# A change to a kernel

A Trainium2 kernel in raw Bass. Each change is traced through the code before it is run; then its result is given, and at the end why.

## The inputs

From the reference program:

~~~python
kernel_name = 'mk_conv_seq_d1_conv_nchw16_fcec8b'
_drawn_inputs = setup_inputs
def setup_inputs(seed: int = 0):
    np.random.seed(seed)
    _w = jnp.asarray
    def _rec_inputs():
        import jax
        import jax.numpy as jnp
        _gk = jax.random.key(seed)
        x = -0.003879 + 1.002 * jax.random.normal(jax.random.fold_in(_gk, 1), (1, 16, 88, 88), jnp.float32)
        return x
    x = _rec_inputs()
    def _L0_conv_setup():
        import jax, jax.numpy as jnp
        import numpy as np
        NMEM, NSEQ, C, WF, HF = (30, 16, 256, 22, 22)
        WL, HL = (88, 88)
        ALPHA = 20.0
        def _bilinear(x, size):
            return jax.image.resize(x, x.shape[:-2] + tuple(size), method='bilinear', antialias=False)
        key = jax.random.key(seed)
        k1, k2, k3, k4 = jax.random.split(key, 4)
        return {'test_scores': jax.random.normal(k1, (1, NSEQ, WL, HL), jnp.float32), 'train_labels': jax.random.uniform(k2, (NMEM, NSEQ, WL, HL), jnp.float32), 'test_feat': jax.random.normal(k3, (1, NSEQ, C, WF, HF), jnp.float32), 'train_feats': jax.random.normal(k4, (NMEM, NSEQ, C, WF, HF), jnp.float32), 'softmax_temp': jnp.full((1,), 50.0, jnp.float32)}
    _L0_conv_all = _L0_conv_setup()
    _L0_conv_in = {k: v for k, v in _L0_conv_all.items() if k in ('train_labels', 'test_feat', 'train_feats', 'softmax_temp', )}
    del _L0_conv_all
    return {
        "x": x,
        "L0_conv_train_labels": _L0_conv_in["train_labels"],
        "L0_conv_test_feat": _L0_conv_in["test_feat"],
        "L0_conv_train_feats": _L0_conv_in["train_feats"],
        "L0_conv_softmax_temp": _L0_conv_in["softmax_temp"],
    }
def setup_inputs(seed=0):
    import zlib
    import numpy as np
    out = dict(_drawn_inputs(seed))
    spreads = {}
    factors = {'L0_conv_train_labels': 6.938, 'L0_conv_test_feat': 6.713, 'L0_conv_train_feats': 6.945}
    for name, (base, spread) in spreads.items():
        noise = np.random.default_rng([zlib.crc32(name.encode()), seed]).standard_normal(out[name].shape)
        drawn = base * np.exp(spread * noise) if base else spread * noise
        out[name] = jnp.asarray(drawn.astype(out[name].dtype))
    for name, factor in factors.items():
        out[name] = (out[name] * factor).astype(out[name].dtype)
    return out
~~~

## The kernel

This version passes the check below.

~~~python
from contextlib import ExitStack
import concourse.bass as bass
from concourse import mybir
ALU = mybir.AluOpType
ACT = mybir.ActivationFunctionType
AX = mybir.AxisListType
F32 = mybir.dt.float32
F32R = mybir.dt.float32r
BF16 = mybir.dt.bfloat16
I32 = mybir.dt.int32
P = 128
NMEM, NSEQ, C, WF, HF = 30, 16, 256, 22, 22
WL, HL = 88, 88
PIX = WF * HF
CC = C // P
JT = 4
JP = PIX // JT
U = 6
BODIES = NMEM // U
PAIRS = NMEM * NSEQ
TWO = 2 * NMEM
SLOT = NMEM + 1
NCOL = NSEQ * SLOT
RAW = 20
SUM = 10
RK = 4
LAB = 4
TSC = 3
PART = 3
BANKS = 6
SQUARE = 16
SCALE = 3
ROUND = 2
SPREAD = 4
LABELS = 2
FIN = 5
STEPS = 3
RSQ = 2 + 3 * STEPS
MAGIC = 0x5F3759DF
LIMIT = 64.0
ALPHA = 20.0
GX = HF + 1
UPS = 4
ROUND_DONE = 64
MAPS_DONE = 160
MIX = 9
def upsampling():
    import numpy as np
    up = np.zeros((5, WF, 3, WL), np.float32)
    for o in range(WL):
        at = (o + 0.5) * WF / WL - 0.5
        lo = int(np.floor(at))
        f = at - lo
        y0, y1 = max(lo, 0), min(lo + 1, WF - 1)
        if y0 == y1:
            up[0, y0, 0, o], up[1, y0, 1, o], up[0, y0, 2, o] = 1.0, 2.0, 1.0
        else:
            up[0, y0, 0, o], up[0, y1, 0, o], up[2, y0, 0, o] = (1 - f) ** 2, f * f, 2 * f * (1 - f)
            up[1, y0, 1, o], up[1, y1, 1, o] = 2 * (1 - f) ** 2, 2 * f * f
            up[3, y0, 1, o] = up[4, y0, 1, o] = 2 * f * (1 - f)
            up[0, y0, 2, o], up[0, y1, 2, o] = 1 - f, f
    return up.reshape(5 * WF, 3 * WL)
def along():
    import numpy as np
    w = np.zeros((5, GX, UPS), np.float32)
    for x in range(GX):
        for k in range(UPS):
            h = (k + 0.5) / UPS
            h = 1.0 if x == 0 else 0.0 if x == GX - 1 else h
            w[:, x, k] = ((1 - h) ** 2 / (NMEM - 1), h * h / (NMEM - 1), h * (1 - h) / (NMEM - 1), 1 - h, h)
    return w.reshape(1, 5 * GX * UPS)
def build(nc, x, labels, test_feat, train_feats, temp, c_up, c_along, out):
    with ExitStack() as ctx:
        def sb(name, shape, dt=F32):
            return ctx.enter_context(nc.sbuf_tensor(name, shape, dt))
        def sem(name):
            return ctx.enter_context(nc.semaphore(name))
        raw_all = sb("raw_all", [P, RAW, CC, PIX])
        raw = [raw_all[:, s] for s in range(RAW)]
        sq_all = sb("sq_all", [P, 2, CC, PIX])
        sq = [sq_all[:, s] for s in range(2)]
        sumsq = sb("sumsq", [P, SUM, PIX])
        rkb = [sb(f"rkb{s}", [P, PIX]) for s in range(RK)]
        tsc_all = sb("tsc_all", [P, TSC, CC, PIX])
        tsc = [tsc_all[:, s] for s in range(TSC)]
        hi_all = sb("hi_all", [P, PART * CC * PIX], F32R)
        lo_all = sb("lo_all", [P, PART * CC * PIX], F32R)
        hi, lo = ([part[:, s * CC * PIX:(s + 1) * CC * PIX].rearrange("p (c k) -> p c k", c=CC) for s in range(PART)]
                  for part in (hi_all, lo_all))
        te_both = sb("te_both", [P, 2, CC, PIX])
        te_raw, te_sc = te_both[:, 0], te_both[:, 1]
        te_ss = sb("te_ss", [P, PIX])
        te_rkb = sb("te_rkb", [P, PIX])
        te_hi = sb("te_hi", [P, 2 * CC * PIX], F32R)
        te_lo = sb("te_lo", [P, 2 * CC * PIX], F32R)
        first6 = sb("first6", [P, 32])
        first7 = sb("first7", [P, 32])
        hots = sb("hots", [P, 64])
        root_r = sb("root_r", [P, JP])
        rk_rows = sb("rk_rows", [P, JP])
        rkd = nc.dram_tensor("rkd", (2, 7, PIX), F32, kind="Internal").ap()
        lab_rows = sb("lab_rows", [60, PIX])
        lab_down = sb("lab_down", [60, PIX // 2])
        labb = [sb(f"labb{s}", [JP, PIX]) for s in range(LAB)]
        labd = nc.dram_tensor("labd", (2, NMEM, PIX), F32, kind="Internal").ap()
        junk = [sb(f"junk{t}", [JP, PIX], BF16) for t in range(JT)]
        den = sb("den", [JP, 2, JT * NMEM])
        num = sb("num", [JP, 2, JT * NMEM])
        rden = sb("rden", [JP, JT * NMEM])
        quot = sb("quot", [JP, JT, SLOT])
        dsum = sb("dsum", [JP, JT])
        tops = sb("tops", [JP, JT])
        lows = sb("lows", [JP, JT])
        tempc = sb("tempc", [P, 1])
        bias = sb("bias", [P, 1])
        hot = sb("hot", [1, 1], I32)
        GP = 5 * WF
        quotd = nc.dram_tensor("quotd", (2, PIX, SLOT), F32, kind="Internal").ap()
        one = sb("one", [GP, HF, SLOT])
        other = sb("other", [GP, HF, SLOT])
        prods = sb("prods", [GP, HF, NMEM])
        gram = sb("gram", [GP, HF])
        up = sb("up", [GP, 3, WL])
        ways = sb("ways", [WL, 5, GX * UPS])
        lines = sb("lines", [WL, 3, HF + 2])
        terms = sb("terms", [WL, 5, GX * UPS])
        both = sb("both", [WL, GX * UPS])
        spreads = sb("spreads", [WL, GX * UPS])
        means = sb("means", [WL, GX * UPS])
        ones = sb("ones", [WL, GX * UPS])
        inverse = sb("inverse", [WL, HL])
        certain = sb("certain", [WL, HL])
        xin = sb("xin", [WL, HL])
        blend = sb("blend", [WL, HL])
        psum = [ctx.enter_context(nc.psum_tensor(f"banks{h}", [P, 4, 512], F32)) for h in range(2)]
        s_bank = [psum[b // 4][0:JP, b % 4, 0:PIX] for b in range(BANKS)]
        n_bank = psum[1][:, 2]
        line_bank = psum[1][0:WL, 3, 0:3 * HF].rearrange("p (k x) -> p k x", k=3)
        te_bank = psum[1][:, 3, 0:PIX]
        n_sum, n_y, n_z = (n_bank[:, k * P:k * P + JP] for k in range(3))
        const_in, lab_in, te_in, x_in = sem("const_in"), sem("lab_in"), sem("te_in"), sem("x_in")
        tr_in = [sem(f"tr_in{s}") for s in range(RAW)]
        rk_out, labd_out, te_rkb_in, quot_out, maps_in = (sem(k) for k in ("rk_out", "labd_out", "te_rkb_in", "quot_out", "maps_in"))
        rkb_in = [sem(f"rkb_in{s}") for s in range(RK)]
        labb_in = [sem(f"labb_in{s}") for s in range(LAB)]
        inited = sem("inited")
        squared, added, normed, root, mulled, rounded, rest = (
            sem(k) for k in ("squared", "added", "normed", "root", "mulled", "rounded", "rest"))
        te_squared, te_added, te_heated, te_scaled, te_rounded, te_ready = (
            sem(k) for k in ("te_squared", "te_added", "te_heated", "te_scaled", "te_rounded", "te_ready"))
        scored, exped, summed = sem("scored"), sem("exped"), sem("summed")
        lab_sum, divided = sem("lab_sum"), sem("divided")
        hot_ready, maxed, lowered = sem("hot_ready"), sem("maxed"), sem("lowered")
        paired, summed_up, lined, evened, mixed, inverted, certified, blended = (
            sem(k) for k in ("paired", "summed_up", "lined", "evened", "mixed", "inverted", "certified", "blended"))
        out_done = sem("out_done")
        SCORED0, SUMMED0, DIVIDED0 = 2 * JT, BANKS, FIN
        tr_v = train_feats.rearrange("m n (p c) h w -> m n p c (h w)", c=CC)
        te_v = test_feat.rearrange("o n (p c) h w -> (o n) p c (h w)", c=CC)
        lab_v = labels.rearrange("m n (h y r) x -> n h m y r x", h=2, r=UPS)
        def lab_of(region):
            return region[0:60].rearrange("p (y r x) -> p y r x", y=WF // 2, r=2)
        lab_first = lab_of(raw_all[:, RAW - 2:RAW].rearrange("p u c k -> p (u c k)"))
        lab_later = lab_of(te_both[:, :, :, :].rearrange("p u c k -> p (u c k)"))
        def slots():
            for s in range(TWO):
                yield s, s // NMEM, s % NMEM // U, s % U
        def either(eng, sequences):
            eng.wait_ge(hot_ready, 1)
            is_hot = eng.value_load(hot[0:1, 0:1], min_val=0, max_val=1)
            with eng.If(is_hot == 0):
                sequences(guarded=False)
            with eng.Else():
                sequences(guarded=True)
        block = ctx.enter_context(nc.Block())
        @block.sync
        def _(sp):
            def load(s, m, n):
                sp.dma_start(raw[s % RAW], tr_v[m, n]).then_inc(tr_in[s % RAW], 16)
            def labels_of(region, n):
                for h in range(2):
                    sp.dma_start(region[30 * h:30 * h + NMEM], lab_v[n, h, :, :, 1:3, :]).then_inc(lab_in, 16)
            def keep_labels(n, par):
                sp.wait_ge(lab_sum, n * 2 + 2)
                for h in range(2):
                    sp.dma_start(labd[par, :, h * (PIX // 2):(h + 1) * (PIX // 2)],
                                 lab_down[30 * h:30 * h + NMEM, :]).then_inc(labd_out, 16)
            def keep_roots(b, par, n_rows):
                sp.wait_ge(root, b * RSQ + RSQ)
                for g in range(4):
                    sp.dma_start(rkd[par, 0:n_rows, g * JP:(g + 1) * JP], rk_rows[32 * g:32 * g + n_rows, :]).then_inc(rk_out, 16)
            def spread(s, b):
                sp.dma_start(rkb[s % RK][:, :], rkd[b % 2, s % U:s % U + 1, :].broadcast_to((P, PIX))).then_inc(rkb_in[s % RK], 16)
            def spread_test(b):
                sp.dma_start(te_rkb[:, :], rkd[b % 2, 6:7, :].broadcast_to((P, PIX))).then_inc(te_rkb_in, 16)
            def spread_labels(s, par):
                sp.dma_start(labb[s % LAB][:, :],
                             labd[par, s % NMEM:s % NMEM + 1, :].broadcast_to((JP, PIX))).then_inc(labb_in[s % LAB], 16)
            def keep_quotients(n, par):
                sp.wait_ge(divided, n * FIN + (DIVIDED0 + FIN))
                for t in range(JT):
                    sp.dma_start(quotd[par, t * JP:(t + 1) * JP, :], quot[:, t, :]).then_inc(quot_out, 16)
            def neighbours(par, kind):
                whole = quotd[par].rearrange("(y x) m -> y x m", y=WF)
                at = kind * WF
                if kind == 4:
                    sp.dma_start(one[at:at + WF, 0:HF - 1, :], whole[:, 1:HF, :]).then_inc(maps_in, 16)
                else:
                    sp.dma_start(one[at:at + WF, :, :], whole).then_inc(maps_in, 16)
                dx, dy = ((0, 0), (1, 0), (0, 1), (1, 1), (0, 1))[kind]
                sp.dma_start(other[at:at + WF - dy, 0:HF - dx, :], whole[dy:WF, dx:HF, :]).then_inc(maps_in, 16)
            def load_scores(n):
                sp.wait_ge(blended, n * 2 + 2)
                sp.dma_start(xin[:, :], x[0, (n + (NSEQ - 1)) % NSEQ]).then_inc(x_in, 16)
            def keep_result(n):
                sp.wait_ge(blended, n * 2 + 4)
                sp.dma_start(out[0, (n + (NSEQ - 1)) % NSEQ], blend[:, :]).then_inc(out_done, 16)
            for done, many in ((quot_out, ROUND_DONE), (maps_in, MAPS_DONE), (x_in, 16), (out_done, 16)):
                sp.sem_inc(done, many)
            sp.dma_start(tempc[:, :], temp.rearrange("(o t) -> o t", o=1).broadcast_to((P, 1))).then_inc(const_in, 16)
            sp.dma_start(te_raw, te_v[0]).then_inc(te_in, 16)
            sp.dma_start(up[:, :, :], c_up.rearrange("p (k y) -> p k y", k=3)).then_inc(const_in, 16)
            sp.dma_start(ways[:, :, :].rearrange("p k x -> p (k x)"), c_along.broadcast_to((WL, 5 * GX * UPS))).then_inc(const_in, 16)
            for q in range(U):
                load(q, q, 0)
            labels_of(lab_first, 0)
            for q in range(U, RAW - 2):
                load(q, q, 0)
            sp.wait_ge(lab_sum, 1)
            for q in range(RAW - 2, RAW):
                load(q, q, 0)
            keep_labels(0, 0)
            keep_roots(0, 0, 7)
            sp.wait_ge(labd_out, 32)
            for q in range(LABELS):
                spread_labels(q, 0)
            sp.wait_ge(rk_out, 64)
            spread_test(0)
            for q in range(SPREAD):
                spread(q, 0)
            with sp.Fori(0, NSEQ // 2) as n2:
                for s, par, i, u in slots():
                    q, n = n2 * TWO + s, n2 * 2 + par
                    b = s // U + 1
                    if u == 0:
                        sp.wait_ge(mulled, q + SCALE)
                        keep_roots(n2 * (TWO // U) + b, b % 2, 7 if i == 2 else U)
                    if u == U - SPREAD:
                        sp.wait_ge(rk_out, (n2 * (TWO // U) + b) * 64 + 64)
                        if i == 2:
                            spread_test(b)
                    sp.wait_ge(mulled, q + 1)
                    spread(s + SPREAD, (s + SPREAD) // U)
                    if (s + LABELS) % NMEM == 0:
                        sp.wait_ge(labd_out, n * 32 + 64)
                    sp.wait_ge(summed, q * JT + (SUMMED0 + JT * (LABELS - LAB + 1)))
                    spread_labels(s + LABELS, (s + LABELS) // NMEM % 2)
                    load(s + RAW, (s + RAW) % NMEM, (n2 * 2 + (s + RAW) // NMEM) % NSEQ)
                    if i == 0 and u == 1:
                        sp.wait_ge(te_ready, n + 1)
                        sp.dma_start(te_raw, te_v[(n + 1) % NSEQ]).then_inc(te_in, 16)
                    if i == 3 and u == 3:
                        sp.wait_ge(te_ready, n + 2)
                        labels_of(lab_later, (n + 1) % NSEQ)
                    if i == 4 and u == 2:
                        keep_labels(n + 1, 1 - par)
                    if i == 0 and u == 2:
                        keep_quotients(n, par)
                    if i == 0 and u == 4:
                        sp.wait_ge(quot_out, n * ROUND_DONE + 2 * ROUND_DONE)
                        sp.wait_ge(paired, n + 1)
                        sp.wait_ge(lined, n + 1)
                    if i == 0 and u >= 4 or i == 1 and u in (1, 3, 4):
                        neighbours(par, u - 4 if i == 0 else 2 + (1, 3, 4).index(u))
                    if i == 1 and u == 5:
                        load_scores(n)
                    if i == 4 and u == 1:
                        keep_result(n)
            load_scores(NSEQ)
            keep_quotients(NSEQ, 0)
            sp.wait_ge(quot_out, NSEQ * ROUND_DONE + 2 * ROUND_DONE)
            sp.wait_ge(paired, NSEQ + 1)
            sp.wait_ge(lined, NSEQ + 1)
            for kind in range(5):
                neighbours(0, kind)
            keep_result(NSEQ)
            for s in range(RAW):
                sp.wait_ge(tr_in[s], (PAIRS // RAW + 1) * 16)
            for q in range(PAIRS, PAIRS + SPREAD):
                sp.wait_ge(rkb_in[q % RK], (q // RK + 1) * 16)
            for q in range(PAIRS, PAIRS + LABELS):
                sp.wait_ge(labb_in[q % LAB], (q // LAB + 1) * 16)
            sp.wait_ge(out_done, (NSEQ + 2) * 16)
        @block.scalar
        def _(act):
            def square(q, s, loads):
                act.wait_ge(tr_in[s % RAW], loads * 16)
                if not isinstance(q, int) or q >= 2:
                    act.wait_ge(added, q - 1)
                act.activation(sq[s % 2], raw[s % RAW], ACT.Square).then_inc(squared, 1)
            def round_up(q, s):
                act.wait_ge(mulled, q + 1)
                if not isinstance(q, int) or q >= PART:
                    act.wait_ge(scored, q * JT + (SCORED0 - JT * (PART - 1)))
                act.copy(hi[s % PART], tsc[s % TSC]).then_inc(rounded, 1)
            def column(of, par, s, t):
                return of[:, par, t * NMEM + s % NMEM:t * NMEM + s % NMEM + 1]
            def exps(q, s, par, t, guarded):
                bank = s_bank[(s * JT + t) % BANKS]
                if guarded:
                    act.wait_ge(lowered, q * JT + (t + 1))
                    act.activation(bank, bank, ACT.Exp, bias=lows[:, t:t + 1], accum_out=column(den, par, s, t)).then_inc(exped, 1)
                else:
                    act.wait_ge(scored, q * JT + (SCORED0 + t + 1))
                    act.activation(bank, bank, ACT.Exp, accum_out=column(den, par, s, t)).then_inc(exped, 1)
            def square_test(n):
                act.wait_ge(te_in, n * 16 + 16)
                act.activation(te_sc, te_raw, ACT.Square).then_inc(te_squared, 1)
            def heat_test(n):
                act.wait_ge(evened, n + 1)
                act.wait_ge(te_rkb_in, n * 16 + 16)
                act.wait_ge(const_in, 48)
                act.activation(te_bank, te_rkb[:, :], ACT.Copy, scale=tempc[:, 0:1]).then_inc(te_heated, 1)
            def round_test(n, par):
                act.wait_ge(te_scaled, n * CC + CC)
                act.copy(te_hi[:, par * (CC * PIX):(par + 1) * (CC * PIX)], te_sc.rearrange("p c k -> p (c k)")).then_inc(te_rounded, 1)
            def even(n):
                act.wait_ge(lined, n + 2)
                act.wait_ge(mixed, n * MIX + MIX)
                act.copy(lines[:, :, 1:HF + 1], line_bank).then_inc(evened, 1)
            def certify(n):
                act.wait_ge(inverted, n + 2)
                act.wait_ge(blended, n * 2 + 2)
                act.activation(certain[:, :], inverse[:, :], ACT.Exp, scale=ALPHA, bias=bias[0:WL, 0:1]).then_inc(certified, 1)
            act.sem_inc(evened, 1)
            act.sem_inc(certified, 1)
            square_test(0)
            for q in range(SQUARE):
                square(q, q, 1)
            heat_test(0)
            round_test(0, 0)
            for q in range(ROUND):
                round_up(q, q)
            def sequences(guarded):
                with act.Fori(0, NSEQ // 2) as n2:
                    for s, par, i, u in slots():
                        q, n = n2 * TWO + s, n2 * 2 + par
                        if i == 0 and u == 0:
                            act.wait_ge(divided, n * FIN + DIVIDED0)
                        exps(q, s, par, 0, guarded)
                        square(q + SQUARE, s + SQUARE, n2 * (TWO // RAW) + ((s + SQUARE) // RAW + 1))
                        exps(q, s, par, 1, guarded)
                        exps(q, s, par, 2, guarded)
                        round_up(q + ROUND, s + ROUND)
                        exps(q, s, par, 3, guarded)
                        if i == 1 and u == 0:
                            square_test(n + 1)
                        if i == 2 and u == 3:
                            even(n)
                        if i == 2 and u == 4:
                            heat_test(n + 1)
                        if i == 2 and u == 5:
                            round_test(n + 1, 1 - par)
                        if i == 3 and u == 3:
                            certify(n)
            either(act, sequences)
            even(NSEQ)
            certify(NSEQ)
        @block.gpsimd
        def _(pool):
            pool.memset(first7[:, :], 1.0).then_inc(inited, 1)
            pool.memset(first6[:, :], 1.0).then_inc(inited, 1)
            pool.memset(hots[:, :], 0.0).then_inc(inited, 1)
            pool.memset(one[:, :, :], 0.0).then_inc(inited, 1)
            pool.memset(other[:, :, :], 0.0).then_inc(inited, 1)
            pool.memset(lines[:, :, :], 0.0).then_inc(inited, 1)
            pool.memset(ones[:, :], 1.0).then_inc(inited, 1)
            pool.wait_ge(inited, 3)
            pool.memset(first7[:, 1:7], 0.0).then_inc(inited, 1)
            pool.memset(first6[:, 1:6], 0.0).then_inc(inited, 1)
            pool.memset(hots[:, 31:32], 1.0).then_inc(inited, 1)
            pool.memset(bias[:, :], -ALPHA).then_inc(inited, 1)
            pool.memset(den[:, 1, :], 1.0).then_inc(inited, 1)
            pool.memset(num[:, 1, :], 1.0).then_inc(inited, 1)
            def add(q, s, bodies=0):
                pool.wait_ge(squared, q + 1)
                if s >= SUM:
                    pool.wait_ge(normed, bodies + ((s - SUM) // U + 1))
                pool.tensor_tensor(sumsq[:, s % SUM, :], sq[s % 2][:, 0, :], sq[s % 2][:, 1, :], ALU.add).then_inc(added, 1)
            def scale(q, s, loads):
                pool.wait_ge(rkb_in[s % RK], loads * 16)
                if not isinstance(q, int) or q >= TSC:
                    pool.wait_ge(rest, q - (TSC - 1))
                pool.tensor_tensor(tsc[s % TSC], raw[s % RAW], rkb[s % RK][:, :].rearrange("p (o k) -> p o k", o=1).broadcast_to((P, CC, PIX)),
                                  ALU.mult).then_inc(mulled, 1)
            def add_test(n):
                pool.wait_ge(te_squared, n + 1)
                pool.tensor_tensor(te_ss[:, :], te_sc[:, 0, :], te_sc[:, 1, :], ALU.add).then_inc(te_added, 1)
            def rest_test(n, par):
                pool.wait_ge(te_rounded, n + 1)
                at = slice(par * (CC * PIX), (par + 1) * (CC * PIX))
                pool.tensor_tensor(te_lo[:, at], te_sc.rearrange("p c k -> p (c k)"), te_hi[:, at].bitcast(F32),
                                   ALU.subtract).then_inc(te_ready, 1)
            def pair_up(n):
                pool.wait_ge(maps_in, n * MAPS_DONE + 2 * MAPS_DONE)
                pool.wait_ge(summed_up, n + 1)
                pool.tensor_tensor(prods[:, :, :], one[:, :, 0:NMEM], other[:, :, 0:NMEM], ALU.mult).then_inc(paired, 1)
            def phases(ap):
                return ap.rearrange("p (x k) -> p x k", k=UPS)
            def weigh(n, k):
                if k == 0:
                    pool.wait_ge(evened, n + 2)
                    pool.wait_ge(inverted, n + 1)
                    pool.wait_ge(blended, n * 2 + 2)
                line, x0 = ((0, 0), (0, 1), (1, 0), (2, 0), (2, 1))[k]
                seen = lines[:, line, x0:x0 + GX].rearrange("p (x o) -> p x o", o=1).broadcast_to((WL, GX, UPS))
                pool.tensor_tensor(phases(terms[:, k, :]), phases(ways[:, k, :]), seen, ALU.mult).then_inc(mixed, 1)
            def gather(n, k):
                done = n * MIX + MIX
                if k == 0:
                    pool.wait_ge(mixed, done + 2)
                    pool.tensor_tensor(both[:, :], terms[:, 0, :], terms[:, 1, :], ALU.add).then_inc(mixed, 1)
                elif k == 1:
                    pool.wait_ge(mixed, done + 6)
                    pool.tensor_tensor(spreads[:, :], both[:, :], terms[:, 2, :], ALU.add).then_inc(mixed, 1)
                    pool.wait_ge(mixed, done + 7)
                    pool.tensor_tensor(spreads[:, :], spreads[:, :], ones[:, :], ALU.add).then_inc(mixed, 1)
                else:
                    pool.wait_ge(mixed, done + 5)
                    pool.tensor_tensor(means[:, :], terms[:, 3, :], terms[:, 4, :], ALU.add).then_inc(mixed, 1)
            def finish(n):
                pool.wait_ge(certified, n + 2)
                pool.wait_ge(mixed, n * MIX + 2 * MIX)
                pool.tensor_tensor(certain[:, :], certain[:, :], means[:, 2:2 + HL], ALU.mult).then_inc(blended, 1)
                pool.wait_ge(blended, n * 2 + 3)
                pool.wait_ge(x_in, n * 16 + 32)
                pool.wait_ge(out_done, n * 16 + 16)
                pool.tensor_tensor(blend[:, :], certain[:, :], xin[:, :], ALU.add).then_inc(blended, 1)
            pool.wait_ge(inited, 13)
            pool.sem_inc(paired, 1)
            pool.sem_inc(mixed, MIX)
            pool.sem_inc(blended, 2)
            add_test(0)
            for q in range(SQUARE):
                add(q, q)
            for q in range(SCALE):
                scale(q, q, 1)
            rest_test(0, 0)
            with pool.Fori(0, NSEQ // 2) as n2:
                for s, par, i, u in slots():
                    q, n = n2 * TWO + s, n2 * 2 + par
                    add(q + SQUARE, s + SQUARE, n2 * (TWO // U))
                    scale(q + SCALE, s + SCALE, n2 * (TWO // RK) + ((s + SCALE) // RK + 1))
                    if i == 1 and u == 0:
                        add_test(n + 1)
                    if i == 2 and u == 0:
                        pair_up(n)
                    if i == 2 and u == 4:
                        weigh(n, 0)
                        weigh(n, 1)
                        weigh(n, 2)
                    if i == 2 and u == 5:
                        weigh(n, 3)
                        weigh(n, 4)
                        gather(n, 0)
                    if i == 3 and u == 0:
                        gather(n, 1)
                        gather(n, 2)
                    if i == 3 and u == 0:
                        rest_test(n + 1, 1 - par)
                    if i == 3 and u == 5:
                        finish(n)
            pair_up(NSEQ)
            for k in range(5):
                weigh(NSEQ, k)
            for k in range(3):
                gather(NSEQ, k)
            finish(NSEQ)
        @block.vector
        def _(dve):
            def inverse_root(b, step):
                done = b * RSQ + step
                bits = root_r[:, :].bitcast(I32)
                if step == 0:
                    dve.wait_ge(normed, b + 1)
                    dve.tensor_scalar(n_y.bitcast(I32), n_sum.bitcast(I32), 1, None, ALU.arith_shift_right).then_inc(root, 1)
                    return
                dve.wait_ge(root, done)
                if step == 1:
                    dve.tensor_scalar(bits, n_y.bitcast(I32), -1.0, float(MAGIC), ALU.mult, ALU.add).then_inc(root, 1)
                elif step % 3 == 2:
                    dve.tensor_tensor(n_y, n_sum, root_r[:, :], ALU.mult).then_inc(root, 1)
                elif step % 3 == 0:
                    dve.scalar_tensor_tensor(out=n_z, in0=n_y, scalar=-0.5, in1=root_r[:, :], op0=ALU.mult, op1=ALU.mult).then_inc(root, 1)
                else:
                    if step == RSQ - 1 and not (isinstance(b, int) and b == 0):
                        dve.wait_ge(rk_out, b * 64)
                    dve.scalar_tensor_tensor(out=rk_rows[:, :] if step == RSQ - 1 else root_r[:, :], in0=n_z, scalar=1.5, in1=root_r[:, :],
                                             op0=ALU.add, op1=ALU.mult).then_inc(root, 1)
            def take_rest(q, s):
                dve.wait_ge(rounded, q + 1)
                dve.tensor_tensor(lo[s % PART], tsc[s % TSC], hi[s % PART].bitcast(F32), ALU.subtract).then_inc(rest, 1)
            def scale_test(n, c):
                if c == 0:
                    dve.wait_ge(te_heated, n + 1)
                dve.tensor_tensor(te_sc[:, c, :], te_raw[:, c, :], te_bank, ALU.mult).then_inc(te_scaled, 1)
            def add_labels(region, n):
                dve.wait_ge(lab_in, n * 32 + 32)
                mid = region.rearrange("p y r (x q) -> p y r x q", q=UPS)
                half = lab_rows[:, :].rearrange("p (y x q) -> p y x q", x=HF, q=2)
                dve.tensor_tensor(half, mid[:, :, 0, :, 1:3], mid[:, :, 1, :, 1:3], ALU.add).then_inc(lab_sum, 1)
                dve.wait_ge(lab_sum, n * 2 + 1)
                if not isinstance(n, int):
                    dve.wait_ge(labd_out, n * 32)
                dve.tensor_tensor(lab_down[:, :].rearrange("p (y x) -> p y x", x=HF), half[:, :, :, 0], half[:, :, :, 1],
                                  ALU.add).then_inc(lab_sum, 1)
            def weigh(q, s, par, t):
                dve.wait_ge(exped, q * JT + (t + 1))
                at = t * NMEM + s % NMEM
                dve.tensor_tensor_reduce(out=junk[t][:, :], in0=s_bank[(s * JT + t) % BANKS], in1=labb[s % LAB][:, :], scale=1.0, scalar=0.0,
                                         op0=ALU.mult, op1=ALU.add, accum_out=num[:, par, at:at + 1]).then_inc(summed, 1)
            def lower(q, s, t):
                dve.wait_ge(scored, q * JT + (SCORED0 + t + 1))
                dve.tensor_reduce(tops[:, t:t + 1], s_bank[(s * JT + t) % BANKS], AX.X, ALU.max).then_inc(maxed, 1)
                dve.wait_ge(maxed, q * JT + (t + 1))
                dve.tensor_scalar(lows[:, t:t + 1], tops[:, t:t + 1], -1.0, None, ALU.mult).then_inc(lowered, 1)
            def finish(n, par):
                done = n * FIN + DIVIDED0
                each = quot[:, :, 0:NMEM]
                dve.wait_ge(summed, n * (NMEM * JT) + SUMMED0)
                dve.reciprocal(rden[:, :], den[:, par, :]).then_inc(divided, 1)
                dve.wait_ge(divided, done + 1)
                dve.wait_ge(quot_out, n * ROUND_DONE + ROUND_DONE)
                dve.scalar_tensor_tensor(out=each, in0=num[:, par, :].rearrange("p (t m) -> p t m", t=JT), scalar=0.25,
                                         in1=rden[:, :].rearrange("p (t m) -> p t m", t=JT), op0=ALU.mult, op1=ALU.mult).then_inc(divided, 1)
                dve.wait_ge(divided, done + 2)
                dve.tensor_reduce(dsum[:, :], each, AX.X, ALU.add).then_inc(divided, 1)
                dve.wait_ge(divided, done + 3)
                dve.tensor_scalar(quot[:, :, NMEM], dsum[:, :], 1.0 / NMEM, None, ALU.mult).then_inc(divided, 1)
                dve.wait_ge(divided, done + 4)
                dve.tensor_tensor(each, each, quot[:, :, NMEM:SLOT].broadcast_to((JP, JT, NMEM)), ALU.subtract).then_inc(divided, 1)
            def sum_up(n):
                dve.wait_ge(paired, n + 2)
                dve.wait_ge(lined, n + 1)
                dve.tensor_reduce(gram[:, :], prods[:, :, :], AX.X, ALU.add).then_inc(summed_up, 1)
            def invert(n):
                dve.wait_ge(mixed, n * MIX + 2 * MIX)
                dve.wait_ge(certified, n + 1)
                dve.reciprocal(inverse[:, :], spreads[:, 2:2 + HL]).then_inc(inverted, 1)
            dve.sem_inc(divided, DIVIDED0)
            dve.sem_inc(summed_up, 1)
            dve.sem_inc(inverted, 1)
            dve.sem_inc(summed, SUMMED0)
            dve.wait_ge(const_in, 48)
            dve.tensor_scalar(hot[:, :], tempc[0:1, :], tempc[0:1, 0:1], LIMIT * LIMIT, ALU.mult, ALU.is_gt).then_inc(hot_ready, 1)
            add_labels(lab_first, 0)
            for step in range(RSQ):
                inverse_root(0, step)
            for c in range(CC):
                scale_test(0, c)
            for q in range(ROUND):
                take_rest(q, q)
            for step in range(RSQ):
                inverse_root(1, step)
            dve.wait_ge(inited, 13)
            def sequences(guarded):
                with dve.Fori(0, NSEQ // 2) as n2:
                    for s, par, i, u in slots():
                        q, n = n2 * TWO + s, n2 * 2 + par
                        dve.wait_ge(summed, q * JT + SUMMED0)
                        dve.wait_ge(labb_in[s % LAB], n2 * (TWO // LAB * 16) + (s // LAB * 16 + 16))
                        for t in range(JT):
                            if guarded:
                                lower(q, s, t)
                            weigh(q, s, par, t)
                            if t == 2:
                                take_rest(q + ROUND, s + ROUND)
                            if u >= 3 and (u - 3) * JT + t < RSQ:
                                inverse_root(n2 * (TWO // U) + (s // U + 2), (u - 3) * JT + t)
                        if i == 0 and u == 1:
                            finish(n, 1 - par)
                        if i == 2 and u == 1:
                            sum_up(n)
                        if i == 2 and u >= 4:
                            scale_test(n + 1, u - 4)
                        if i == 3 and u == 2:
                            invert(n)
                        if i == 4 and u == 0:
                            add_labels(lab_later, n + 1)
            either(dve, sequences)
            finish(NSEQ, 1)
            sum_up(NSEQ)
            invert(NSEQ)
        @block.tensor
        def _(pe):
            pe.sem_inc(scored, SCORED0)
            def norm(b, s, test):
                pe.wait_ge(added, b * U + U)
                if test is not None:
                    pe.wait_ge(te_added, test + 1)
                if not (isinstance(b, int) and b == 0):
                    pe.wait_ge(root, b * RSQ)
                rows = U if test is None else U + 1
                for r in range(rows):
                    for g in range(4):
                        at = slice(g * JP, (g + 1) * JP)
                        mm = pe.matmul(n_bank[32 * g:32 * g + 32, 0:JP],
                                       (first6 if test is None else first7)[:, :] if r == 0 else hots[:, 31 - r:63 - r],
                                       te_ss[:, at] if r == U else sumsq[:, (s + r) % SUM, at],
                                       start=(r == 0), stop=(r == rows - 1))
                mm.then_inc(normed, 1)
            def te_part(part, par, c, t):
                at = (par * CC + c) * PIX + t * JP
                return part[:, at:at + JP]
            def scores(q, s, par, t):
                if t == 0:
                    pe.wait_ge(rest, q + 1)
                pe.wait_ge(summed, q * JT + (t + 1))
                for k, (te, c, part) in enumerate([(te_hi, 0, hi), (te_hi, 0, lo), (te_hi, 1, hi), (te_hi, 1, lo),
                                                   (te_lo, 0, hi), (te_lo, 1, hi)]):
                    mm = pe.matmul(s_bank[(s * JT + t) % BANKS], te_part(te, par, c, t), part[s % PART][:, c, :],
                                   start=(k == 0), stop=(k == 5))
                mm.then_inc(scored, 1)
            def lay_lines(n):
                pe.wait_ge(summed_up, n + 2)
                pe.wait_ge(maps_in, n * MAPS_DONE + 2 * MAPS_DONE)
                pe.wait_ge(evened, n + 1)
                pe.wait_ge(te_scaled, n * CC + CC)
                for k in range(3):
                    mm = pe.matmul(line_bank[:, k, :], up[:, k, :], gram[:, :] if k < 2 else one[:, :, NMEM], start=True, stop=True)
                mm.then_inc(lined, 1)
            pe.sem_inc(lined, 1)
            pe.wait_ge(const_in, 48)
            pe.wait_ge(inited, 10)
            norm(0, 0, 0)
            norm(1, U, None)
            with pe.Fori(0, NSEQ // 2) as n2:
                for s, par, i, u in slots():
                    q, n = n2 * TWO + s, n2 * 2 + par
                    if i == 0 and u == 0:
                        pe.wait_ge(te_ready, n + 1)
                    for t in range(JT):
                        scores(q, s, par, t)
                    if u == 2:
                        norm(n2 * (TWO // U) + (s // U + 2), (s // U + 2) * U, n + 1 if i == 1 else None)
                        if i == 2:
                            lay_lines(n)
            lay_lines(NSEQ)
_INS = ["x", "L0_conv_train_labels", "L0_conv_test_feat", "L0_conv_train_feats", "L0_conv_softmax_temp"]
def kernel(**inputs):
    import numpy as np
    import concourse.bacc as bacc
    from concourse.bass_utils import run_bass_kernel_spmd
    nc = bacc.Bacc("TRN2", target_bir_lowering=False, num_devices=1)
    arrays = {name: np.ascontiguousarray(inputs[name]) for name in _INS}
    arrays |= {"c_up": upsampling(), "c_along": along()}
    args = [nc.dram_tensor(name, a.shape, mybir.dt.from_np(a.dtype), kind="ExternalInput").ap() for name, a in arrays.items()]
    out = nc.dram_tensor("out", (1, NSEQ, WL, HL), F32, kind="ExternalOutput").ap()
    build(nc, *args, out)
    r = run_bass_kernel_spmd(nc, [arrays], core_ids=[0])
    return r.results[0]["out"]
~~~

## The check

Each version is built for the chip and then run in the instruction-level simulator with its race detector on. The run must end, and the outputs must be finite and agree with the reference within bounds. A version can fail by a data race, a semaphore race, a deadlock, NaN or inf, wrong values, a read of memory that it has not written, or a refusal by the build. The simulator fills memory that was never written with NaN and refuses most reads of bytes that still belong to an earlier tile. The race detector takes semaphore waits and drains, with what follows from them, as order. Queue order serves between TensorE's matmuls and transposes, except in the row-tile case below; on another engine it does not order a compute instruction's write after an earlier compute instruction's read, whatever the distance. It also counts as data races, when nothing orders them, two engines on one PSUM bank and 32-partition quadrant, reads included; two matmuls from different row tiles of one tiling mode into one bank and quadrant; and two Pool instructions in which different Q7 cores both read or both write the same 16 partitions, the cores being counted from each operand's start partition. A wait on an engine's compute instruction covers its earlier compute instructions. Most reads of SBUF or PSUM bytes last written under another tensor's name are refused, padding included.

## Change 1, to the kernel above

~~~diff
--- before.py
+++ after.py
@@ -26,12 +26,14 @@
 RK = 4
 LAB = 4
 TSC = 3
-PART = 3
+HI = 4
+LO = 3
 BANKS = 6
 SQUARE = 16
-SCALE = 3
-ROUND = 2
-SPREAD = 4
+SCALE = 4
+ROUND = 3
+REST = 2
+SPREAD = 5
 LABELS = 2
 FIN = 5
 STEPS = 3
@@ -83,10 +85,10 @@
         rkb = [sb(f"rkb{s}", [P, PIX]) for s in range(RK)]
         tsc_all = sb("tsc_all", [P, TSC, CC, PIX])
         tsc = [tsc_all[:, s] for s in range(TSC)]
-        hi_all = sb("hi_all", [P, PART * CC * PIX], F32R)
-        lo_all = sb("lo_all", [P, PART * CC * PIX], F32R)
-        hi, lo = ([part[:, s * CC * PIX:(s + 1) * CC * PIX].rearrange("p (c k) -> p c k", c=CC) for s in range(PART)]
-                  for part in (hi_all, lo_all))
+        hi_all = sb("hi_all", [P, HI * CC * PIX], F32R)
+        lo_all = sb("lo_all", [P, LO * CC * PIX], F32R)
+        hi, lo = ([part[:, s * CC * PIX:(s + 1) * CC * PIX].rearrange("p (c k) -> p c k", c=CC) for s in range(many)]
+                  for part, many in ((hi_all, HI), (lo_all, LO)))
         te_both = sb("te_both", [P, 2, CC, PIX])
         te_raw, te_sc = te_both[:, 0], te_both[:, 1]
         te_ss = sb("te_ss", [P, PIX])
@@ -103,7 +105,6 @@
         lab_down = sb("lab_down", [60, PIX // 2])
         labb = [sb(f"labb{s}", [JP, PIX]) for s in range(LAB)]
         labd = nc.dram_tensor("labd", (2, NMEM, PIX), F32, kind="Internal").ap()
-        junk = [sb(f"junk{t}", [JP, PIX], BF16) for t in range(JT)]
         den = sb("den", [JP, 2, JT * NMEM])
         num = sb("num", [JP, 2, JT * NMEM])
         rden = sb("rden", [JP, JT * NMEM])
@@ -237,30 +238,33 @@
             sp.wait_ge(rk_out, 64)
             spread_test(0)
             for q in range(SPREAD):
+                if q >= RK:
+                    sp.wait_ge(mulled, q - RK + 1)
                 spread(q, 0)
+            keep_roots(1, 1, U)
             with sp.Fori(0, NSEQ // 2) as n2:
                 for s, par, i, u in slots():
                     q, n = n2 * TWO + s, n2 * 2 + par
                     b = s // U + 1
-                    if u == 0:
-                        sp.wait_ge(mulled, q + SCALE)
-                        keep_roots(n2 * (TWO // U) + b, b % 2, 7 if i == 2 else U)
                     if u == U - SPREAD:
                         sp.wait_ge(rk_out, (n2 * (TWO // U) + b) * 64 + 64)
                         if i == 2:
                             spread_test(b)
-                    sp.wait_ge(mulled, q + 1)
+                    sp.wait_ge(mulled, q + (SPREAD - RK + 1))
                     spread(s + SPREAD, (s + SPREAD) // U)
                     if (s + LABELS) % NMEM == 0:
                         sp.wait_ge(labd_out, n * 32 + 64)
                     sp.wait_ge(summed, q * JT + (SUMMED0 + JT * (LABELS - LAB + 1)))
                     spread_labels(s + LABELS, (s + LABELS) // NMEM % 2)
                     load(s + RAW, (s + RAW) % NMEM, (n2 * 2 + (s + RAW) // NMEM) % NSEQ)
+                    if u == U - 1:
+                        sp.wait_ge(mulled, q + 1)
+                        keep_roots(n2 * (TWO // U) + (b + 1), (b + 1) % 2, 7 if i == 1 else U)
                     if i == 0 and u == 1:
-                        sp.wait_ge(te_ready, n + 1)
+                        sp.wait_ge(te_ready, n * CC + CC)
                         sp.dma_start(te_raw, te_v[(n + 1) % NSEQ]).then_inc(te_in, 16)
                     if i == 3 and u == 3:
-                        sp.wait_ge(te_ready, n + 2)
+                        sp.wait_ge(te_ready, n * CC + 2 * CC)
                         labels_of(lab_later, (n + 1) % NSEQ)
                     if i == 4 and u == 2:
                         keep_labels(n + 1, 1 - par)
@@ -274,7 +278,7 @@
                         neighbours(par, u - 4 if i == 0 else 2 + (1, 3, 4).index(u))
                     if i == 1 and u == 5:
                         load_scores(n)
-                    if i == 4 and u == 1:
+                    if i == 4 and u == 3:
                         keep_result(n)
             load_scores(NSEQ)
             keep_quotients(NSEQ, 0)
@@ -300,9 +304,9 @@
                 act.activation(sq[s % 2], raw[s % RAW], ACT.Square).then_inc(squared, 1)
             def round_up(q, s):
                 act.wait_ge(mulled, q + 1)
-                if not isinstance(q, int) or q >= PART:
-                    act.wait_ge(scored, q * JT + (SCORED0 - JT * (PART - 1)))
-                act.copy(hi[s % PART], tsc[s % TSC]).then_inc(rounded, 1)
+                if not isinstance(q, int) or q >= HI:
+                    act.wait_ge(scored, q * JT + (SCORED0 - JT * (HI - 1)))
+                act.copy(hi[s % HI], tsc[s % TSC]).then_inc(rounded, 1)
             def column(of, par, s, t):
                 return of[:, par, t * NMEM + s % NMEM:t * NMEM + s % NMEM + 1]
             def exps(q, s, par, t, guarded):
@@ -359,9 +363,9 @@
                             even(n)
                         if i == 2 and u == 4:
                             heat_test(n + 1)
-                        if i == 2 and u == 5:
+                        if i == 3 and u == 0:
                             round_test(n + 1, 1 - par)
-                        if i == 3 and u == 3:
+                        if i == 3 and u == 5:
                             certify(n)
             either(act, sequences)
             even(NSEQ)
@@ -396,11 +400,11 @@
             def add_test(n):
                 pool.wait_ge(te_squared, n + 1)
                 pool.tensor_tensor(te_ss[:, :], te_sc[:, 0, :], te_sc[:, 1, :], ALU.add).then_inc(te_added, 1)
-            def rest_test(n, par):
-                pool.wait_ge(te_rounded, n + 1)
-                at = slice(par * (CC * PIX), (par + 1) * (CC * PIX))
-                pool.tensor_tensor(te_lo[:, at], te_sc.rearrange("p c k -> p (c k)"), te_hi[:, at].bitcast(F32),
-                                   ALU.subtract).then_inc(te_ready, 1)
+            def rest_test(n, par, c):
+                if c == 0:
+                    pool.wait_ge(te_rounded, n + 1)
+                at = slice((par * CC + c) * PIX, (par * CC + c + 1) * PIX)
+                pool.tensor_tensor(te_lo[:, at], te_sc[:, c, :], te_hi[:, at].bitcast(F32), ALU.subtract).then_inc(te_ready, 1)
             def pair_up(n):
                 pool.wait_ge(maps_in, n * MAPS_DONE + 2 * MAPS_DONE)
                 pool.wait_ge(summed_up, n + 1)
@@ -443,12 +447,16 @@
             add_test(0)
             for q in range(SQUARE):
                 add(q, q)
-            for q in range(SCALE):
+            for q in range(TSC):
                 scale(q, q, 1)
-            rest_test(0, 0)
+            for c in range(CC):
+                rest_test(0, 0, c)
+            for q in range(TSC, SCALE):
+                scale(q, q, q // RK + 1)
             with pool.Fori(0, NSEQ // 2) as n2:
                 for s, par, i, u in slots():
                     q, n = n2 * TWO + s, n2 * 2 + par
+                    pool.wait_ge(rest, q + (REST + 1))
                     add(q + SQUARE, s + SQUARE, n2 * (TWO // U))
                     scale(q + SCALE, s + SCALE, n2 * (TWO // RK) + ((s + SCALE) // RK + 1))
                     if i == 1 and u == 0:
@@ -458,17 +466,18 @@
                     if i == 2 and u == 4:
                         weigh(n, 0)
                         weigh(n, 1)
+                    if i == 2 and u == 5:
                         weigh(n, 2)
-                    if i == 2 and u == 5:
                         weigh(n, 3)
+                    if i == 3 and u == 0:
                         weigh(n, 4)
                         gather(n, 0)
-                    if i == 3 and u == 0:
+                    if i == 3 and u in (1, 2):
+                        rest_test(n + 1, 1 - par, u - 1)
+                    if i == 3 and u == 3:
                         gather(n, 1)
                         gather(n, 2)
-                    if i == 3 and u == 0:
-                        rest_test(n + 1, 1 - par)
-                    if i == 3 and u == 5:
+                    if i == 4 and u == 1:
                         finish(n)
             pair_up(NSEQ)
             for k in range(5):
@@ -499,7 +508,7 @@
                                              op0=ALU.add, op1=ALU.mult).then_inc(root, 1)
             def take_rest(q, s):
                 dve.wait_ge(rounded, q + 1)
-                dve.tensor_tensor(lo[s % PART], tsc[s % TSC], hi[s % PART].bitcast(F32), ALU.subtract).then_inc(rest, 1)
+                dve.tensor_tensor(lo[s % LO], tsc[s % TSC], hi[s % HI].bitcast(F32), ALU.subtract).then_inc(rest, 1)
             def scale_test(n, c):
                 if c == 0:
                     dve.wait_ge(te_heated, n + 1)
@@ -517,7 +526,7 @@
             def weigh(q, s, par, t):
                 dve.wait_ge(exped, q * JT + (t + 1))
                 at = t * NMEM + s % NMEM
-                dve.tensor_tensor_reduce(out=junk[t][:, :], in0=s_bank[(s * JT + t) % BANKS], in1=labb[s % LAB][:, :], scale=1.0, scalar=0.0,
+                dve.tensor_tensor_reduce(out=s_bank[(s * JT + t) % BANKS], in0=s_bank[(s * JT + t) % BANKS], in1=labb[s % LAB][:, :], scale=1.0, scalar=0.0,
                                          op0=ALU.mult, op1=ALU.add, accum_out=num[:, par, at:at + 1]).then_inc(summed, 1)
             def lower(q, s, t):
                 dve.wait_ge(scored, q * JT + (SCORED0 + t + 1))
@@ -558,7 +567,7 @@
                 inverse_root(0, step)
             for c in range(CC):
                 scale_test(0, c)
-            for q in range(ROUND):
+            for q in range(REST):
                 take_rest(q, q)
             for step in range(RSQ):
                 inverse_root(1, step)
@@ -573,8 +582,8 @@
                             if guarded:
                                 lower(q, s, t)
                             weigh(q, s, par, t)
-                            if t == 2:
-                                take_rest(q + ROUND, s + ROUND)
+                            if t == 0:
+                                take_rest(q + REST, s + REST)
                             if u >= 3 and (u - 3) * JT + t < RSQ:
                                 inverse_root(n2 * (TWO // U) + (s // U + 2), (u - 3) * JT + t)
                         if i == 0 and u == 1:
@@ -583,7 +592,7 @@
                             sum_up(n)
                         if i == 2 and u >= 4:
                             scale_test(n + 1, u - 4)
-                        if i == 3 and u == 2:
+                        if i == 3 and u == 4:
                             invert(n)
                         if i == 4 and u == 0:
                             add_labels(lab_later, n + 1)
@@ -616,9 +625,10 @@
                 if t == 0:
                     pe.wait_ge(rest, q + 1)
                 pe.wait_ge(summed, q * JT + (t + 1))
-                for k, (te, c, part) in enumerate([(te_hi, 0, hi), (te_hi, 0, lo), (te_hi, 1, hi), (te_hi, 1, lo),
-                                                   (te_lo, 0, hi), (te_lo, 1, hi)]):
-                    mm = pe.matmul(s_bank[(s * JT + t) % BANKS], te_part(te, par, c, t), part[s % PART][:, c, :],
+                high, low = hi[s % HI], lo[s % LO]
+                for k, (te, c, part) in enumerate([(te_hi, 0, high), (te_hi, 0, low), (te_hi, 1, high), (te_hi, 1, low),
+                                                   (te_lo, 0, high), (te_lo, 1, high)]):
+                    mm = pe.matmul(s_bank[(s * JT + t) % BANKS], te_part(te, par, c, t), part[:, c, :],
                                    start=(k == 0), stop=(k == 5))
                 mm.then_inc(scored, 1)
             def lay_lines(n):
@@ -638,7 +648,7 @@
                 for s, par, i, u in slots():
                     q, n = n2 * TWO + s, n2 * 2 + par
                     if i == 0 and u == 0:
-                        pe.wait_ge(te_ready, n + 1)
+                        pe.wait_ge(te_ready, n * CC + CC)
                     for t in range(JT):
                         scores(q, s, par, t)
                     if u == 2:
~~~

### Trace

1. Hunks in order, no judgement.
- Constants: PART=3 becomes HI=4 and LO=3; SCALE 4, ROUND 3, REST 2, SPREAD 5.
- `hi_all` gets 4 slots, `lo_all` keeps 3; the four `junk` tensors go.
- SP prologue: a fifth `spread` behind a `mulled` wait, and `keep_roots(1, 1, U)`.
- SP loop: `keep_roots` moves from u==0 to u==5, one block ahead; the `mulled` wait becomes q+2; `te_ready` counts CC per sequence; `keep_result` moves to i4 u3.
- ACT: `round_up` uses HI; `round_test` goes to i3 u0, `certify` to i3 u5.
- Pool: `rest_test` is split by c; the prologue is reordered; the loop gains `wait_ge(rest, q + 3)`; weigh, gather and finish are spread out.
- DVE: `take_rest` moves to t==0 with REST=2; the reduce writes into `s_bank`; `invert` moves to i3 u4.
- PE: slot indices and the `te_ready` count.

2. Space. One more `hi` slot is 2*484*4 = 3872 B per partition. `junk` freed 4*484*2 = 3872 B. The sum is unchanged.

3. In-place reduce: `out=s_bank[...], in0=s_bank[...]`. The dtype is F32, so the PSUM write is four bytes wide, which the Trainium skill's PSUM page permits for VectorE; only one tensor input is in PSUM, `labb` being SBUF. Does PE overwrite the bank early? Index 4q+t reuses the bank of 4q+t-6; `pe.wait_ge(summed, q*JT + (t+1))` with SUMMED0=6 needs index 4q+t-6 done, exactly that reduce. ACT's earlier write is ordered by `exped`. The next matmul group has start=True, so DVE's leftover products are overwritten. Closed.

4. `lo` slots. `take_rest(q+2)` writes lo[(q+2)%3], last read by scores(q-1). The `rounded` wait reaches round_up(q+2), whose `scored` wait is 4(q+2)+8-12 = 4q+4, covering scores only through q-2. Is scores(q-1) unordered? The call now follows weigh(q, t=0), which waited `exped` 4q+1; exps(q,0) waited `scored` 8+4q+1 (guarded: through `lowered`), and that includes all of scores(q-1). The move to t==0, after `weigh`, still closes it. The prologue writes lo 0 and 1 only.

5. `hi` slots. round_up(q+3) writes hi[(q+3)%4], held by q-1. Its wait is `scored` 4(q+3)+8-12 = 4q+8, meaning scores(q-1) is complete. DVE's read of the same slot in take_rest(q-1) is covered because scores(q-1) waited `rest` >= q. Prologue round_up 0..2 fill fresh slots; round_up(3) in trip 0 does too.

6. `tsc`: scale(q+4) writes slot (q+1)%3, held by q+1, and needs `rest` >= q+2. The new wait for q+3 exceeds that. In the prologue, scale(3) waits `rest` >= 1 and rkb_in[3] >= 16; of `mulled`, take_rest(0) needs only 1, so it arrives.

7. Does the new Pool wait make a cycle? Pool trip q needs take_rest(q+2) from DVE trip q. That needs round_up(q+2) (ACT trip q-1; prologue for q=0) and scale(q+2) (Pool trip q-2; prologue for 0 and 1). exps(q) need scores(q), hence take_rest(q) from DVE trip q-2. ACT's square(q+16) needs add(q+14), Pool trip q-2. round_up(q+3) needs scale(q+3), Pool trip q-1. All point backward. Last trip q=479 waits rest 482; DVE supplies take_rest up to 481, count 482. No cycle.

8. Spreads. Prologue spread(4) waits mulled 1, freeing rkb[0]; scale(4) waits (4//4+1)*16 = 32. In the loop spread(q+5) reuses the slot of q+1, and `mulled` q+2 covers scale(q+1). Row: at u==1, (s+5)%6 = 0 of the next block, directly after the `rk_out` wait. At u==0 row 5 of the current block is used, already stored. The tail waits q=480..484; rkb_in[0] reaches 122*16.

9. `keep_roots`. At q=6k+5 SP stores block k+2 into rkd[k%2]. Readers were spreads 6k..6k+5; `mulled` 6k+6 closes them. Does `root` arrive? inverse_root(k+2) ends at DVE trip 6k+5, t=2, which needs labels issued at SP trip 6k+3 and spread(6k+7) from SP trip 6k+2. Its last step waits rk_out (k+2)*64, stored through SP trip 6k-1. For k=0 the prologue's keep_roots(1) supplies 128. Test row: i==1 at b+1 is block 3, the same block whose norm has test data and whose `spread_test` runs at i==2. `rk_out` batches never overlap: block k+2 is awaited at block k+1, u==1.

10. Tail of `rk_out`. The last keep_roots is block 81, at q=479; formerly block 80 was last and was awaited at u==2. No line now waits for 82*64. Does anything collide? It writes rkd[1], whose block-79 readers are closed by mulled 480; `rk_rows` has no later writer. Only an unseen end-of-block semaphore clear could meet these increments; no such line is printed. It stays a small residue.

11. Test features. rest_test(n+1, c) runs at i3 u1 and u2, adding 2 to `te_ready`; PE needs 2n+2, SP at i0 u1 needs 2n+2, and at i3 u3 2n+4. SP at i3 u3 waits on Pool trip u2, whose spread came from u1. `te_both` is relabelled only after both halves are done. The slice (par*CC+c)*PIX matches `te_part`. round_test at i3 u0 waits te_scaled from DVE i2 u4 and u5.

12. Map arithmetic. `mixed` rises with weigh 0..4 to done+5, gather 0 to +6, gather 1 to +8, gather 2 to +9; each wait names an earlier value. invert at DVE i3 u4 needs Pool i3 u3, which needs only DVE i3 u3 t=0. certify at ACT i3 u5 follows; finish at Pool i4 u1 needs it; keep_result at SP i4 u3 follows that. The next sequence's weigh waits `inverted` and `blended`.

13. Weighing. The riskiest new access is DVE's write to `lo`, closed by `dve.wait_ge(exped, ...)` in the preceding `weigh`. The unwaited last `rk_out` batch has no printed conflict. The forecast is a pass.

Verdict before the run: it passes the check (chance of passing: 84 in 100).

### Result

The version failed with a semaphore race.

~~~text
SemaphoreRace: The program ends on core 0 but no engine of the core is ordered after these semaphore increments. Wait for each on core 0 before the program ends (a plain Pool drain also waits for Pool's own DMAs):
  semaphore $124 rk_out: SP (I-1336) (incremented it to 5200), SP (I-1337) (incremented it to 5216), SP (I-1338) (incremented it to 5232), SP (I-1339) (incremented it to 5248)
~~~

## Trying a fix

Step 10 found this: `keep_roots` for block 81 brings `rk_out` from 5184 to 5248 = 82*64, and I-1336 to I-1339 are its four DMAs. A repair can supply a wait for 5248; SP's closing waits suit it, since nothing reads these rows.

~~~diff
--- before.py
+++ after.py
@@ -295,4 +295,5 @@
             for q in range(PAIRS, PAIRS + LABELS):
                 sp.wait_ge(labb_in[q % LAB], (q // LAB + 1) * 16)
+            sp.wait_ge(rk_out, (PAIRS // U + 2) * 64)
             sp.wait_ge(out_done, (NSEQ + 2) * 16)
         @block.scalar
~~~

`PAIRS // U + 2` is 82: two batches in the prologue and 80 in the loop, four increments of 16 each, so the wait asks for exactly the final 5248. SP has issued all of these DMAs by then, so the wait can end. It adds no memory and holds back no other engine. The message names no other semaphore, and the other DMA counts have final waits. The remaining risk is a fault that this one hid. Chance of passing: 93 in 100.

The patched version passed the check.

The pass confirms that one closing wait on SP is enough and that the check finds no second fault behind the message; nothing was run on a chip. The patch cures the fault: the program's end now follows the last four stores. No hunk of the change is given up, only the freedom to end before an unread store has landed. No other uncovered DMA total shows. No run tested the single hunks alone.

## Why change 1 failed

The rule comes from the message: some engine must be ordered after every DMA's semaphore increment before the program ends.

In the kernel before the change, the last batch was block 80, issued at u == 0 and awaited at u == 2 with 5184, its exact total. With the change, that same value is still the largest that SP or DVE waits for.

No run shows whether late increments would do harm on a chip.

The trace in hindsight. Step 10 went wrong. It counted correctly, "No line now waits for 82*64", and then tied any failure to "an unseen end-of-block semaphore clear", calling the batch "a small residue". The assumption left unchecked was that an increment needs a later clear or a colliding access to be a fault. The end of the program suffices.

The printed SP tail pointed there: it waits for the surplus loads of `tr_in`, `rkb_in` and `labb_in`, whose data never reaches the output, and for `out_done`. The last `rk_out` batch had become a surplus store, likewise issued ahead, without such a line. Nor, as the message shows, does the `out_done` wait cover its increments.

Step 13 repeated the error by asking only for a "printed conflict". The slot, `mulled` and `scored` counts of steps 4 to 9 hold on recount, and the patched version passed with them unchanged.

To carry over. When a change adds DMAs or issues them further ahead of a loop, compare the semaphore's final total with the largest value that any engine waits for. A last batch that no wait covers, nor a plain Pool drain for Pool's own DMAs, fails this check even if its data is never read.
